# A change to a kernel

A Trainium2 kernel in raw Bass. Each change is traced through the code before it is run; then its result is given, and at the end why.

## The inputs

From the reference program:

~~~python
kernel_name = 'mk_seq_preln_d1_jaxref_r8_f338ad'
_drawn_inputs = setup_inputs
def setup_inputs(seed: int=0):
    np.random.seed(seed)
    _w = jnp.asarray
    def _L0_attn_setup():
        import jax, jax.numpy as jnp
        import numpy as np
        B, S, E, H, D = (4, 256, 128, 16, 64)
        def _large_negative_number(dtype):
            return jnp.asarray(-0.7 * jnp.finfo(dtype).max, dtype=dtype)
        key = jax.random.key(seed)
        k1, k2, k3 = jax.random.split(key, 3)
        x = jax.random.normal(k1, (B, S, E), dtype=jnp.float32)
        qkv_w = jax.random.normal(k2, (E, H, 3 * D), dtype=jnp.float32) * (1.0 / np.sqrt(E))
        qkv_b = jnp.zeros((H, 3 * D), dtype=jnp.float32)
        out_w = jax.random.normal(k3, (H, D, E), dtype=jnp.float32) * (1.0 / np.sqrt(H * D))
        out_b = jnp.zeros((E,), dtype=jnp.float32)
        return {'x': x, 'qkv_w': qkv_w, 'qkv_b': qkv_b, 'out_w': out_w, 'out_b': out_b}
    _L0_attn_in = _L0_attn_setup()
    def _L0_ffn_setup():
        import jax, jax.numpy as jnp
        import numpy as np
        TOP_K = 2
        def _ffn(x, gw, uw, dw):
            return jax.nn.silu(x @ gw.T) * (x @ uw.T) @ dw.T
        key = jax.random.key(seed)
        ks = jax.random.split(key, 8)
        w = lambda k, shape: jax.random.normal(k, shape, jnp.float32) * 0.02
        return dict(x=jax.random.normal(ks[0], (4, 256, 128), jnp.float32), gate_w=w(ks[1], (8, 128)), expert_gate=w(ks[2], (8, 352, 128)), expert_up=w(ks[3], (8, 352, 128)), expert_down=w(ks[4], (8, 128, 352)), shared_gate=w(ks[5], (352, 128)), shared_up=w(ks[6], (352, 128)), shared_down=w(ks[7], (128, 352)))
    _L0_ffn_in = _L0_ffn_setup()
    _d = {'L0_attn_x': _L0_attn_in['x'], 'L0_attn_qkv_w': _L0_attn_in['qkv_w'], 'L0_attn_qkv_b': _L0_attn_in['qkv_b'], 'L0_attn_out_w': _L0_attn_in['out_w'], 'L0_attn_out_b': _L0_attn_in['out_b'], 'L0_ffn_gate_w': _L0_ffn_in['gate_w'], 'L0_ffn_expert_gate': _L0_ffn_in['expert_gate'], 'L0_ffn_expert_up': _L0_ffn_in['expert_up'], 'L0_ffn_expert_down': _L0_ffn_in['expert_down'], 'L0_ffn_shared_gate': _L0_ffn_in['shared_gate'], 'L0_ffn_shared_up': _L0_ffn_in['shared_up'], 'L0_ffn_shared_down': _L0_ffn_in['shared_down']}
    _x0 = _d['L0_attn_x']
    _d['L0_attn_x'] = jax.random.normal(jax.random.fold_in(jax.random.key(seed), 1), (1, 2048, 128), dtype=_x0.dtype)
    del _x0
    return _d
def setup_inputs(seed=0):
    import zlib
    import numpy as np
    out = dict(_drawn_inputs(seed))
    spreads = {'L0_attn_qkv_b': (0.0, 0.1), 'L0_attn_out_b': (0.0, 0.1)}
    factors = {'L0_ffn_gate_w': 8.0,
     'L0_ffn_expert_gate': 8.0,
     'L0_ffn_expert_up': 8.0,
     'L0_ffn_expert_down': 8.0,
     'L0_ffn_shared_gate': 5.962,
     'L0_ffn_shared_up': 5.923,
     'L0_ffn_shared_down': 5.963}
    for name, (base, spread) in spreads.items():
        noise = np.random.default_rng([zlib.crc32(name.encode()), seed]).standard_normal(out[name].shape)
        drawn = base * np.exp(spread * noise) if base else spread * noise
        out[name] = jnp.asarray(drawn.astype(out[name].dtype))
    for name, factor in factors.items():
        out[name] = (out[name] * factor).astype(out[name].dtype)
    return out
~~~

## The kernel

This version passes the check below. Parts that the changes do not touch are left out, as marked.

~~~python
from contextlib import ExitStack
import concourse.bass as bass
from concourse import mybir
F32, F32R = mybir.dt.float32, mybir.dt.float32r
F16, BF16, U32 = mybir.dt.float16, mybir.dt.bfloat16, mybir.dt.uint32
ALU, ACT = mybir.AluOpType, mybir.ActivationFunctionType
AX_X = mybir.AxisListType.X
P = 128
T = 2048
BLK = 512
NB = T // BLK
NT = T // P
H, D = 16, 64
PAIRS = H // 2
VW = 2 * D + 1
GROUPS = [(b, p) for b in range(NB) for p in range(2 * (b + 1))]
NG = len(GROUPS)
PRING, STRING, BGRING = 4, 2, 2
LAG = 3
# ... lines 20 to 23 left out
EXPERTS = 8
SHARED = EXPERTS
# ... lines 26 to 29 left out
def spread(units, tasks):
    order, done = [], 0
    for k, unit in enumerate(units):
        order.append(unit)
        upto = -(-len(tasks) * (k + 1) // len(units))
        order += tasks[done:upto]
# ... lines 36 to 42 stand in the diff
        tasks = [("qk", b) for b in range(NB)] + [("v", q) for q in range(4)]
        tasks += [("max", t, c) for t in range(NT) for c in range((t + 4) // 4)]
        cost = {"qk": 1.2, "v": 0.8, "max": 0.6}
        share = [0.55 if GROUPS[n][1] == 2 * GROUPS[n][0] + 1 else 1.0 for n in range(MAX_SLOTS)]
        total = sum(cost[t[0]] for t in tasks)
        room, n = 0.0, -1
        for task in tasks:
            while room < cost[task[0]] / 2:
                n += 1
                room += total * share[n] / sum(share)
            slots[n].append(task)
            room -= cost[task[0]]
        slots[SHIFT_SLOT].append(("shift",))
    if s == 0 and not first:
        slots[3].append(("att_t", 3))
        slots[4].append(("att_y", 3))
    if s == 1:
        for b, n in ((0, 6), (1, 10), (2, 16)):
            slots[n].append(("att_t", b))
            slots[n + 1].append(("att_y", b))
    return slots
def count(slots):
    return sum(map(len, slots))
PROLOGUE = sum((s for s in background(1, False, False)), [])
PROLOGUE = [t for t in PROLOGUE if not t[0].startswith("att")]
# ... lines 68 to 70 left out
TAIL = [("att_t", 3), ("att_y", 3)]
BG_TOTAL = len(PROLOGUE) + N_FIRST + N_LOOP * (PAIRS - 2) + N_LAST + len(TAIL)
assert N_LOOP % BGRING == 0
def bg_base(i, first):
    return len(PROLOGUE) if first else (i - 1) * N_LOOP + (len(PROLOGUE) + N_FIRST)
def bg_bank(k_static):
    return k_static % BGRING
def wait(eng, sem, value):
    if not isinstance(value, int) or value > 0:
        eng.wait_ge(sem, value)
def layer_kernel(nc, x_t, qkv_w, qk_bias_in, v_bias, out_w, out_bias, gate_w_t, ffn_w, out_t):
    ctx = ExitStack()
    with ctx:
        def sb(name, shape, dtype):
            return ctx.enter_context(nc.sbuf_tensor(name, shape, dtype))
        def psum(name, shape, dtype):
            return ctx.enter_context(nc.psum_tensor(name, shape, dtype))
        def sem(name):
            return ctx.enter_context(nc.semaphore(name))
        res = sb("res", [P, T], F32)
        xn = sb("xn", [P, T], F32)
# ... lines 92 to 98 stand in the diff
        v32 = sb("v32", [P, 2, 4, D], F32)
        prob = sb("prob", [P, PRING, 2 * BLK], F32)
        p_hi = sb("p_hi", [P, PRING, 2 * BLK], F16)
        p_lo = sb("p_lo", [P, PRING, 2 * BLK], F16)
        row_max = sb("row_max", [P, NT, NB], F32)
# ... lines 104 to 111 stand in the diff
        w_raw = [sb(f"w_raw{s}", [P, 3 * D], F32) for s in range(2)]
        w_hi = [sb(f"w_hi{s}", [P, 2 * D], F32R) for s in range(2)]
        w_lo = [sb(f"w_lo{s}", [P, 2 * D], F32R) for s in range(2)]
        qk_bias = [sb(f"qk_bias{s}", [P, 1], F32) for s in range(2)]
# ... lines 116 to 127 left out
        gate_w = sb("gate_w", [P, EXPERTS], F32)
        lg = sb("lg", [P, NT, EXPERTS], F32)
        lg_max = sb("lg_max", [P, NT, 1], F32)
        pr = sb("pr", [P, NT, EXPERTS], F32)
# ... lines 132 to 135 left out
        top_w = sb("top_w", [P, NT, 2], F32)
        wsum = sb("wsum", [P, NT, 1], F32)
# ... lines 138 to 144 stand in the diff
        h_lo = sb("h_lo", [P, HRING, BLK], F32R)
        sq = prob[:, 0:2, :].rearrange("p a b -> p (a b)")
        std = prob[:, 2:4, :].rearrange("p a b -> p (a b)")
        pflat = prob[:, :, :].rearrange("p a b -> p (a b)")
# ... lines 149 to 156 stand in the diff
        pv = psum("pv", [P, 2, BLK], F32)
        pv4 = pv[:, :, 0:2 * VW].rearrange("p a (j c) -> p a j c", c=VW)
        mean_bank = [st[:, b // 2, b % 2, :] for b in range(NB)]
        y_bank = [bg[:, 0, :], bg[:, 1, :], pv[:, 0, :], pv[:, 1, :]]
        x_landed, small_landed = sem("x_landed"), sem("small_landed")
        head_w_landed = [sem(f"head_w_landed{s}") for s in range(2)]
        wo_landed, wo_hi_ready, wo_lo_ready = sem("wo_landed"), sem("wo_hi_ready"), sem("wo_lo_ready")
        w_hi_ready, w_lo_ready = sem("w_hi_ready"), sem("w_lo_ready")
        consts, pool_self = sem("consts"), sem("pool_self")
        ones_ready = sem("ones_ready")
        ln_mean, ln_centered, ln_sq, ln_var = sem("ln_mean"), sem("ln_centered"), sem("ln_sq"), sem("ln_var")
        ln_std, ln_rstd, xn_ready = sem("ln_std"), sem("ln_rstd"), sem("xn_ready")
        xn_hi_ready, xn_lo_ready = sem("xn_hi_ready"), sem("xn_lo_ready")
# ... lines 170 to 182 stand in the diff
        w_tok_landed, xw_ready, xw_hi_ready, xw_lo_ready = sem("w_tok_landed"), sem("xw_ready"), sem("xw_hi_ready"), sem("xw_lo_ready")
        e_hi_ready, e_lo_ready = sem("e_hi_ready"), sem("e_lo_ready")
# ... lines 185 to 191 stand in the diff
            if sub_on_pool(n):
                return lo_pool, G_head * pool_per_head + sum(sub_on_pool(k) for k in range(n + 1))
            return lo_dve, G_head * dve_per_head + sum(not sub_on_pool(k) for k in range(n + 1))
        def columns(n):
            b, p = GROUPS[n]
            return (256 if p == 2 * b + 1 else 0), BLK
        def ends_block(n):
            b, p = GROUPS[n]
            return p == 2 * b + 1
        def blk(b):
            return slice(b * BLK, (b + 1) * BLK)
        def tile(t):
            return slice(t * P, (t + 1) * P)
        def max_width(t, c):
            return min(BLK, P * (t + 1) - BLK * c)
        def v_quad(slot, q, lo, hi):
            return v_parts[slot][:, 4 * q:4 * q + 4, lo:hi]
        def pairs(eng, body):
            body(0, True, False)
            with eng.Fori(1, PAIRS - 1) as i:
                body(i, False, False)
            body(PAIRS - 1, False, True)
# ... lines 214 to 222 left out
        def _(sp):
            for b in range(NB):
                sp.dma_start(res[:, blk(b)], x_t[:, blk(b)]).then_inc(x_landed, 16)
            sp.dma_start(obias[:], out_bias).then_inc(small_landed, 16)
            sp.dma_start(gate_w[:], gate_w_t).then_inc(small_landed, 16)
            def head_weights(h, s):
                hs = bass.ds(h, 1)
                sp.dma_start(w_raw[s][:], qkv_w[:, hs, :].rearrange("e h d -> e (h d)")).then_inc(head_w_landed[s], 16)
                sp.dma_start(qk_bias[s][:], qk_bias_in[hs, :, :].rearrange("o p c -> (o p) c")).then_inc(head_w_landed[s], 16)
                sp.dma_start(vb[s][:], v_bias[hs, :].broadcast_to([P, D])).then_inc(head_w_landed[s], 16)
# ... lines 233 to 239 stand in the diff
            head_weights(0, 0)
            head_weights(1, 1)
            dup_and_shift(0, 0, len(PROLOGUE))
            def body(i, first, last):
                base = bg_base(i, first)
                for s in range(2):
                    h = i * 2 + s
                    tasks = sum(background(s, first, last), [])
                    sp.wait_ge(st_ready, h * NG + 1)
                    if s == 0:
                        wait(sp, wo_lo_ready, i)
                        sp.dma_start(wo_raw[:], out_w[bass.ds(i * P, P), :]).then_inc(wo_landed, 16)
# ... lines 252 to 256 left out
            pairs(sp, body)
            def expert_weights(p, s, expert):
                sp.dma_start(e_raw[s][:], ffn_w[bass.ds(expert, 1), :, :].rearrange("o p w -> (o p) w")
                             ).then_inc(e_landed[s], 16)
# ... lines 261 to 267 stand in the diff
                    return
                if not first:
                    sp.wait_ge(xw_ready, p * NB)
                sp.dma_start(w_tok[:], comb_dram[bass.ds(p, 1), :].broadcast_to([P, T])
# ... lines 272 to 274 left out
                sp.wait_ge(e_hi_ready, p + 1)
                sp.wait_ge(e_lo_ready, p + 1)
                expert_weights(p + 2, s, p + 1)
            passes(sp, body)
            for b in range(NB):
                done = (out_copied_act, out_copied_dve)[b % 2]
                sp.wait_ge(done, b // 2 + 1)
                sp.dma_start(out_t[:, blk(b)], xn[:, blk(b)]).then_inc(out_stored, 16)
            sp.wait_ge(out_stored, 16 * NB)
        @block.gpsimd
        def _(pool):
            nc.gpsimd.memset(ones_mean[:], 1.0 / P).then_inc(ones_ready, 1)
            nc.gpsimd.memset(eps[:], EPS).then_inc(consts, 1)
            nc.gpsimd.memset(p_bias[:], P_SCALE_LN).then_inc(consts, 1)
# ... lines 289 to 293 left out
            for i in (ident, ident_bf):
                nc.gpsimd.affine_select(out=i[:], in_=i[:], compare_op=ALU.not_equal, fill=1.0, base=0,
                                        pattern=[[-1, P]], channel_multiplier=1).then_inc(consts, 1)
            nc.gpsimd.affine_select(out=mask_rows[:], in_=mask_rows[:], compare_op=ALU.is_ge, fill=NEG, base=0,
                                    pattern=[[-1, P]], channel_multiplier=1).then_inc(consts, 1)
            nc.gpsimd.affine_select(out=mask_cols[:], in_=mask_cols[:], compare_op=ALU.is_ge, fill=NEG, base=0,
                                    pattern=[[1, P]], channel_multiplier=-1).then_inc(consts, 1)
            for s in range(2):
                nc.gpsimd.memset(v_parts[s][:, :, D:D + 1], 1.0).then_inc(consts, 1)
# ... lines 303 to 315 stand in the diff
                pool.wait_ge(exp_done, G + 1)
                ring = n % PRING
                a = prob[:, ring].rearrange("p (k c) -> p k c", k=2)[:, :, lo:hi]
# ... lines 319 to 335 stand in the diff
                for b in range(NB):
                    act.wait_ge(ln_centered, turn * NB + b + 1)
                    nc.scalar.activation(sq[:, blk(b)], xn[:, blk(b)], ACT.Square).then_inc(ln_sq, 1)
                for b in range(NB):
                    act.wait_ge(ln_var, turn * NB + b + 1)
                    nc.scalar.activation(std[:, blk(b)], y_bank[b], ACT.Sqrt, bias=eps[:]).then_inc(ln_std, 1)
                for b in range(NB):
                    act.wait_ge(xn_ready, turn * NB + b + 1)
                    nc.scalar.copy(xn_hi[:, blk(b)], xn[:, blk(b)]).then_inc(xn_hi_ready, 1)
            def split_head_weights(h, s, landed):
                act.wait_ge(head_w_landed[s], landed)
                nc.scalar.copy(w_hi[s][:], w_raw[s][:, 0:2 * D]).then_inc(w_hi_ready, 1)
# ... lines 348 to 365 stand in the diff
                act.wait_ge(st_ready, G + 1)
                wait(act, p_used, G - PRING + 1)
                src = st[:, n % STRING, :, lo:hi]
                o32 = prob[:, n % PRING].rearrange("p (k c) -> p k c", k=2)[:, :, lo:hi]
# ... lines 370 to 379 stand in the diff
            split_head_weights(1, 1, 48)
            for k, task in enumerate(PROLOGUE):
                background_task(task, k, bg_bank(k), 0, 0)
            def body(i, first, last):
                base, at = bg_base(i, first), bg_base(0 if first else 1, first)
                for s in range(2):
# ... lines 386 to 394 stand in the diff
                            base, at = base + 1, at + 1
                        if n == 10 and not last:
                            split_head_weights(h + 2, s, (i + 2) * 48)
                        if n == 10 and s == 0:
                            act.wait_ge(wo_landed, i * 16 + 16)
# ... lines 400 to 406 stand in the diff
            act.wait_ge(router, 1)
            nc.scalar.activation(pr[:], lg[:], ACT.Exp).then_inc(router_exp, 1)
            for b in range(NB):
                act.wait_ge(comb_t_ready, 1)
                nc.scalar.copy(comb_t[:, blk(b)], mean_bank[b][0:EXPERTS, :]).then_inc(comb_t_copied, 1)
            def expert_hi(p, s, landed):
                act.wait_ge(e_landed[s], landed)
                nc.scalar.copy(e_hi[s][:, 0:3 * FC * P], e_raw[s][:]).then_inc(e_hi_ready, 1)
            def hidden_hi(Q, q):
                act.wait_ge(h_ready, Q + 1)
                wait(act, down_done, Q - HRING + 1)
                nc.scalar.copy(h_hi[:, q % HRING], h32[q % HRING]).then_inc(h_hi_ready, 1)
            expert_hi(0, 1, 16)
            def body(p, s, first, last):
                for q in range(STEPS):
# ... lines 422 to 424 left out
                    if not (first and q == 0):
# ... lines 426 to 428 left out
                    if q == 2:
                        wait(act, down_done, p * STEPS)
                        expert_hi(p + 1, 1 - s, e_count(p, s))
                    if 3 <= q < 3 + NB:
                        b = q - 3
                        act.wait_ge(xw_ready, p * NB + b + 1)
                        nc.scalar.copy(xw_hi[1 - s][:, blk(b)], xw32[:, b % 2]).then_inc(xw_hi_ready, 1)
# ... lines 436 to 439 left out
            for b in (0, 2):
                act.wait_ge(down_done, 8 * STEPS + FC * (b + 1))
                nc.scalar.copy(xn[:, blk(b)], y_bank[b]).then_inc(out_copied_act, 1)
        @block.vector
        def _(dve):
            def layer_norm(turn):
                for b in range(NB):
                    dve.wait_ge(ln_mean, turn * NB + b + 1)
                    nc.vector.tensor_tensor(xn[:, blk(b)], res[:, blk(b)], mean_bank[b], ALU.subtract
                                            ).then_inc(ln_centered, 1)
                for b in range(NB):
                    dve.wait_ge(ln_std, turn * NB + b + 1)
                    nc.vector.reciprocal(std[:, blk(b)], std[:, blk(b)]).then_inc(ln_rstd, 1)
                    dve.wait_ge(ln_rstd, turn * NB + b + 1)
                    nc.vector.tensor_tensor(xn[:, blk(b)], xn[:, blk(b)], std[:, blk(b)], ALU.mult
                                            ).then_inc(xn_ready, 1)
                for b in range(NB):
                    dve.wait_ge(xn_hi_ready, turn * NB + b + 1)
                    nc.vector.tensor_tensor(xn_lo[:, blk(b)], xn[:, blk(b)], xn_hi[:, blk(b)], ALU.subtract
                                            ).then_inc(xn_lo_ready, 1)
            def split_head_weights(h, s):
                dve.wait_ge(w_hi_ready, h + 1)
                nc.vector.tensor_tensor(w_lo[s][:], w_raw[s][:, 0:2 * D], w_hi[s][:], ALU.subtract
                                        ).then_inc(w_lo_ready, 1)
            def background_task(task, k, bank, h, s, maxes, att):
# ... lines 465 to 477 stand in the diff
                    nc.vector.tensor_tensor(v32[:, q % 2], bg[:, bank].rearrange("p (r c) -> p r c", r=4)[:, :, D:P],
                                            vb[s][:].unsqueeze(1).broadcast_to([P, 4, D]), ALU.add
                                            ).then_inc(bg_drained, 1)
                elif task[0] == "max":
                    t, c = task[1:]
                    nc.vector.tensor_reduce(row_max[:, t, c:c + 1], bg[:, bank, 0:max_width(t, c)], AX_X,
                                            ALU.max).then_inc(bg_drained, 1)
                    if (t, c) == (NT - 1, NB - 1):
                        dve.wait_ge(bg_drained, k + 1)
                        nc.vector.tensor_reduce(neg_max[:], row_max[:], AX_X, ALU.max, negate=True
                                                ).then_inc(neg_max_ready, 1)
                elif task[0] == "shift":
# ... lines 490 to 498 stand in the diff
                                            ).then_inc(bg_drained, 1)
            def p_low(h, n):
                G = h * NG + n
# ... lines 502 to 504 left out
                a = prob[:, ring].rearrange("p (k c) -> p k c", k=2)[:, :, lo:hi]
# ... lines 506 to 522 stand in the diff
            layer_norm(0)
            dve.wait_ge(small_landed, 32)
            dve.wait_ge(consts, N_CONST)
            nc.vector.tensor_scalar(res[:], res[:], obias[:, 0:1], None, ALU.add).then_inc(res_ready, 1)
# ... lines 527 to 534 stand in the diff
                    h = i * 2 + s
                    slots = background(s, first, last)
                    for n in range(NG):
                        m = (n - LAG - 1) % NG
                        if ends_block(m) and not (first and s == 0 and m > n):
                            evacuate(h if m < n else h - 1, m, s if m < n else 1 - s)
                        m = (n - 1) % NG
                        units = [None]
                        if not sub_on_pool(m) and not (first and s == 0 and n == 0):
                            units.append((p_low, h if n else h - 1, m))
                        for item in spread(units, slots[n]):
                            if item is None:
                                continue
                            if callable(item[0]):
# ... lines 549 to 554 stand in the diff
                        if n == 10 and s == 0:
                            dve.wait_ge(wo_hi_ready, i + 1)
                            nc.vector.tensor_tensor(wo_lo[:], wo_raw[:], wo_hi[:], ALU.subtract
                                                    ).then_inc(wo_lo_ready, 1)
            pairs(dve, body)
            if not sub_on_pool(NG - 1):
                p_low(H - 1, NG - 1)
            evacuate(H - 1, NG - 1, 1)
            for k, task in zip((BG_TOTAL - 2, BG_TOTAL - 1), TAIL):
                background_task(task, k, bg_bank(k), None, None, None, PAIRS - 1)
# ... lines 565 to 571 left out
            logits = st[:, 0, 0, 0:NT * EXPERTS].rearrange("p (t e) -> p t e", e=EXPERTS)
            nc.vector.tensor_reduce(lg_max[:, :, 0], logits, AX_X, ALU.max).then_inc(router_max, 1)
            dve.wait_ge(router_max, 1)
            own(nc.vector.tensor_tensor(lg[:], logits, lg_max[:].broadcast_to([P, NT, EXPERTS]), ALU.subtract))
            dve.wait_ge(router_exp, 1)
            own(nc.vector.tensor_reduce(pr_sum[:, :, 0], pr[:], AX_X, ALU.add))
            own(nc.vector.reciprocal(pr_sum[:], pr_sum[:]))
            own(nc.vector.tensor_tensor(pr[:], pr[:], pr_sum[:].broadcast_to([P, NT, EXPERTS]), ALU.mult))
# ... lines 580 to 586 left out
            own(nc.vector.scalar_tensor_tensor(out=wsum[:, :, 0], in0=top[:, :, 0], scalar=1e-20, in1=top[:, :, 1],
                                               op0=ALU.add, op1=ALU.add))
            own(nc.vector.reciprocal(wsum[:], wsum[:]))
            own(nc.vector.tensor_tensor(top_w[:], top[:, :, 0:2], wsum[:].broadcast_to([P, NT, 2]), ALU.mult))
            for r in range(2):
                own(nc.vector.tensor_tensor(hot[:, r], iota8[:].broadcast_to([P, NT, EXPERTS]),
                                            top_atf[:, :, r:r + 1].broadcast_to([P, NT, EXPERTS]), ALU.is_equal))
                own(nc.vector.tensor_tensor(hot[:, r], hot[:, r],
                                            top_w[:, :, r:r + 1].broadcast_to([P, NT, EXPERTS]), ALU.mult))
            nc.vector.tensor_tensor(comb[:], hot[:, 0], hot[:, 1], ALU.add).then_inc(comb_ready, 1)
            def expert_lo(p, s):
                dve.wait_ge(e_hi_ready, p + 1)
                nc.vector.tensor_tensor(e_lo[s][:, 0:3 * FC * P], e_raw[s][:], e_hi[s][:, 0:3 * FC * P],
                                        ALU.subtract).then_inc(e_lo_ready, 1)
            def hidden_lo(Q, q):
                dve.wait_ge(h_hi_ready, Q + 1)
                nc.vector.tensor_tensor(h_lo[:, q % HRING], h32[q % HRING], h_hi[:, q % HRING],
                                        ALU.subtract).then_inc(h_lo_ready, 1)
            def weighted_input(p, b):
                if b == 0:
                    dve.wait_ge(w_tok_landed, p * 16 + 16)
                wait(dve, xw_lo_ready, p * NB + b - 1)
                nc.vector.tensor_tensor(xw32[:, b % 2], xn[:, blk(b)], w_tok[:, blk(b)], ALU.mult
                                        ).then_inc(xw_ready, 1)
            def weighted_lo(p, s, b):
                dve.wait_ge(xw_hi_ready, p * NB + b + 1)
                nc.vector.tensor_tensor(xw_lo[s][:, blk(b)], xw32[:, b % 2], xw_hi[s][:, blk(b)], ALU.subtract
                                        ).then_inc(xw_lo_ready, 1)
            expert_lo(0, 1)
            def body(p, s, first, last):
                for q in range(STEPS):
                    Q = p * STEPS + q
                    dve.wait_ge(silu_done, Q + 1)
                    nc.vector.tensor_tensor(h32[q % HRING], silu[q % HRING], st[:, q % 2, 1, :], ALU.mult
                                            ).then_inc(h_ready, 1)
                    if not (first and q == 0):
# ... lines 623 to 633 left out
            for b in (1, 3):
                dve.wait_ge(down_done, 8 * STEPS + FC * (b + 1))
                nc.vector.tensor_copy(xn[:, blk(b)], y_bank[b]).then_inc(out_copied_dve, 1)
        @block.tensor
        def _(pe):
# ... lines 639 to 642 left out
            def layer_norm(turn):
                for b in range(NB):
                    if turn == 0:
                        pe.wait_ge(x_landed, 16 * NB)
                    nc.tensor.matmul(mean_bank[b], ones_mean[:], res[:, blk(b)], start=True, stop=True
                                     ).then_inc(ln_mean, 1)
                for b in range(NB):
                    pe.wait_ge(ln_sq, turn * NB + b + 1)
                    nc.tensor.matmul(y_bank[b], ones_mean[:], sq[:, blk(b)], start=True, stop=True
                                     ).then_inc(ln_var, 1)
            def background_task(task, k, bank, h, s, pair):
                wait(pe, bg_drained, k - BGRING + 1)
                if task[0] == "qk":
                    b = task[1]
                    if b == 0:
                        pe.wait_ge(w_lo_ready, h + 1)
                    mm3(bg[:, bank], w_hi[s][:], w_lo[s][:], xn_hi[:, blk(b)], xn_lo[:, blk(b)], True, True
                        ).then_inc(bg_ready, 1)
                elif task[0] == "v":
                    for r in range(4):
                        mm = nc.tensor.matmul(bg[:, bank, tile(r)], xn[:, tile(4 * task[1] + r)],
                                              w_raw[s][:, D:3 * D], start=True, stop=True)
                    mm.then_inc(bg_ready, 1)
                elif task[0] == "max":
# ... lines 667 to 677 stand in the diff
                    mm.then_inc(bg_ready, 1)
                elif task[0] == "shift":
                    pe.wait_ge(neg_max_ready, h + 1)
# ... lines 681 to 693 stand in the diff
                b, p = GROUPS[n]
                lo, hi = columns(n)
                if k == 0:
                    wait(pe, exp_done, G - STRING + 1)
                if k == 0 and n == 0:
                    pe.wait_ge(shift_landed, h * 16 + 16)
                kt = 2 * p + k
# ... lines 701 to 707 stand in the diff
                    j = kt - 4 * b
                    mm = nc.tensor.matmul(st[:, n % STRING, k, tile(j)], ident_bf[:], mask_cols[:],
# ... lines 710 to 712 left out
            def p_times_v(h, s, n, k):
                b, p = GROUPS[n]
                if k == 0:
                    if n == 0:
                        pe.wait_ge(v_lo_ready, h * 4 + 4)
                    if p == 0:
                        wait(pe, pv_drained, h * NB + b)
                    pe.wait_ge(*lo_sem(h, n))
                kt = 2 * p + k
                for j in range(max(0, kt - 4 * b), 4):
                    out = pv4[:, j // 2, j % 2, :]
                    cols = slice(k * BLK + j * P, k * BLK + (j + 1) * P)
                    nc.tensor.matmul(out, p_hi[:, n % PRING, cols], v_parts[s][:, kt, :],
                                     start=(kt == 0 and j % 2 == 0), stop=False, skip_group_check=True)
                    mm = nc.tensor.matmul(out[:, 0:D + 1], p_lo[:, n % PRING, cols], v_parts[s][:, kt, 0:D + 1],
                                          start=False, stop=(kt == 4 * b + j), skip_group_check=True)
                if k == 1:
                    mm.then_inc(p_used, 1)
# ... lines 731 to 733 left out
            pe.wait_ge(consts, N_CONST)
            for k, task in enumerate(PROLOGUE):
                background_task(task, k, bg_bank(k), 0, 0, None)
            def body(i, first, last):
                base, at = bg_base(i, first), bg_base(0 if first else 1, first)
                for s in range(2):
                    h = i * 2 + s
                    slots = background(s, first, last)
                    for n in range(NG):
                        m = (n - LAG) % NG
# ... lines 744 to 746 left out
                        elif not (first and s == 0):
                            units += [(p_times_v, h - 1, 1 - s, m, 0), (p_times_v, h - 1, 1 - s, m, 1)]
                        for item in spread(units, slots[n]):
                            if callable(item[0]):
                                item[0](*item[1:])
                                continue
                            background_task(item, base, bg_bank(at), h + 1, 1 - s, i if s else i - 1)
                            base, at = base + 1, at + 1
            pairs(pe, body)
            for n in range(NG - LAG, NG):
                for k in range(2):
                    p_times_v(H - 1, 1, n, k)
            for k, task in zip((BG_TOTAL - 2, BG_TOTAL - 1), TAIL):
                background_task(task, k, bg_bank(k), None, None, PAIRS - 1)
            pe.wait_ge(bg_drained, BG_TOTAL)
            layer_norm(1)
            pe.wait_ge(xn_ready, 2 * NB)
            for t in range(NT):
                mm = nc.tensor.matmul(st[:, 0, 0, t * EXPERTS:(t + 1) * EXPERTS], xn[:, tile(t)], gate_w[:],
# ... lines 766 to 768 left out
            for t in range(NT):
                mm = nc.tensor.transpose(mean_bank[t // 4][0:EXPERTS, tile(t % 4)], comb[:, t, :], ident[:])
            mm.then_inc(comb_t_ready, 1)
            pe.wait_ge(ln_std, 2 * NB)
            for b in range(NB):
                nc.tensor.matmul(y_bank[b], ident[:], res[:, blk(b)], start=True, stop=False, skip_group_check=True)
# ... lines 775 to 782 left out
            def body(p, s, first, last):
                pe.wait_ge(e_lo_ready, p + 1)
                for q in range(STEPS):
                    Q = p * STEPS + q
                    b, c = divmod(q, FC)
                    wait(pe, h_ready, Q - 1)
                    g = slice(c * P, (c + 1) * P)
                    u = slice((FC + c) * P, (FC + c + 1) * P)
                    if not first and c == 0:
                        pe.wait_ge(xw_lo_ready, (p - 1) * NB + b + 1)
                    up_hi, up_lo = (xn_hi, xn_lo) if first else (xw_hi[s], xw_lo[s])
                    mm3(st[:, q % 2, 0, :], e_hi[s][:, g], e_lo[s][:, g], xn_hi[:, blk(b)], xn_lo[:, blk(b)],
                        True, True)
                    mm3(st[:, q % 2, 1, :], e_hi[s][:, u], e_lo[s][:, u], up_hi[:, blk(b)], up_lo[:, blk(b)],
# ... lines 797 to 805 left out
def kernel(L0_attn_x, L0_attn_qkv_w, L0_attn_qkv_b, L0_attn_out_w, L0_attn_out_b, L0_ffn_gate_w,
# ... lines 807 to 823 left out
    bias = np.asarray(L0_attn_qkv_b)
# ... lines 825 to 836 left out
    args = [nc.dram_tensor(n, a.shape, mybir.dt.from_np(a.dtype), kind="ExternalInput").ap()
            for n, a in arrays.items()]
    args.append(nc.dram_tensor("out_t", (P, T), F32, kind="ExternalOutput").ap())
# ... lines 840 to 842 left out
~~~

## The check

Each version is built for the chip and then run in the instruction-level simulator with its race detector on. The run must end, and the outputs must be finite and agree with the reference within bounds. A version can fail by a data race, a semaphore race, a deadlock, NaN or inf, wrong values, a read of memory that it has not written, or a refusal by the build. The simulator fills memory that was never written with NaN and refuses most reads of bytes that still belong to an earlier tile. The race detector takes semaphore waits and drains, with what follows from them, as order. Queue order serves between TensorE's matmuls and transposes, except in the row-tile case below; on another engine it does not order a compute instruction's write after an earlier compute instruction's read, whatever the distance. It also counts as data races, when nothing orders them, two engines on one PSUM bank and 32-partition quadrant, reads included; two matmuls from different row tiles of one tiling mode into one bank and quadrant; and two Pool instructions in which different Q7 cores both read or both write the same 16 partitions, the cores being counted from each operand's start partition. A wait on an engine's compute instruction covers its earlier compute instructions. Most reads of SBUF or PSUM bytes last written under another tensor's name are refused, padding included.

## Change 1, to the kernel above

~~~diff
--- before.py
+++ after.py
@@ -36,7 +36,7 @@
         done = upto
     return order
 def sub_on_pool(n):
-    return n % 5 != 2
+    return n % 5 not in (1, 3)
 def background(s, first, last):
     slots = [[] for _ in range(NG)]
     if not (last and s == 1):
@@ -92,7 +92,7 @@
         xn_hi = sb("xn_hi", [P, T], F32R)
         xn_lo = sb("xn_lo", [P, T], F32R)
         q_hihi = [sb(f"q_hihi{s}", [P, T], F32R) for s in range(2)]
-        k_hilo = [sb(f"k_hilo{s}", [P, T], F32R) for s in range(2)]
+        k_lohi = [sb(f"k_lohi{s}", [P, T], F32R) for s in range(2)]
         q_lo_shift = [sb(f"q_lo_shift{s}", [P, T], F32R) for s in range(2)]
         k_hi_one = [sb(f"k_hi_one{s}", [P, T], F32R) for s in range(2)]
         v_parts = [sb(f"v_parts{s}", [P, NT, VW], F16) for s in range(2)]
@@ -104,8 +104,10 @@
         neg_max = sb("neg_max", [P, NT], F32)
         shift_row = sb("shift_row", [NT, P], F32R)
         attn = sb("attn", [P, NT, 2 * D], F32)
-        pv_low = sb("pv_low", [P, 4, D], F32)
+        qk32 = sb("qk32", [P, 2, BLK], F32)
+        pv32 = sb("pv32", [P, 4, VW], F32)
         pv_sum = sb("pv_sum", [P, 4, D], F32)
+        att32 = sb("att32", [P, BLK], F32)
         rden = sb("rden", [P, 4, 1], F32)
         att_hi = sb("att_hi", [P, BLK], F32R)
         att_lo = sb("att_lo", [P, BLK], F32R)
@@ -138,7 +140,6 @@
         iota8 = sb("iota8", [P, 1, EXPERTS], F32)
         hot = sb("hot", [P, 2, NT, EXPERTS], F32)
         comb = sb("comb", [P, NT, EXPERTS], F32)
-        comb_t = sb("comb_t", [EXPERTS, T], F32)
         xw32 = sb("xw32", [P, 2, BLK], F32)
         e_raw = [sb(f"e_raw{s}", [P, 3 * FC * P], F32) for s in range(2)]
         h_hi = sb("h_hi", [P, HRING, BLK], F32R)
@@ -149,8 +150,9 @@
         silu = [pflat[:, k * BLK:(k + 1) * BLK] for k in range(HRING)]
         h32 = [pflat[:, (HRING + k) * BLK:(HRING + k + 1) * BLK] for k in range(HRING)]
         e_hi, e_lo = k_hi_one, q_lo_shift
-        xw_hi, xw_lo = q_hihi, k_hilo
+        xw_hi, xw_lo = q_hihi, k_lohi
         w_tok = attn[:, :, :].rearrange("p a b -> p (a b)")
+        comb_t = w_tok[0:EXPERTS, :]
         comb_dram = nc.dram_tensor("comb_dram", [EXPERTS, T], F32, kind="Internal").ap()
         st = psum("st", [P, STRING, 2, BLK], F32)
         bg = psum("bg", [P, BGRING, BLK], F32)
@@ -170,13 +172,14 @@
         res_ready = sem("res_ready")
         st_ready, exp_done = sem("st_ready"), sem("exp_done")
         lo_dve, lo_pool = sem("lo_dve"), sem("lo_pool")
-        p_used, pv_low_ready, pv_drained = sem("p_used"), sem("pv_low_ready"), sem("pv_drained")
+        p_used, rden_ready, pv_drained, attn_ready = sem("p_used"), sem("rden_ready"), sem("pv_drained"), sem("attn_ready")
         evac_self = sem("evac_self")
         bg_ready, bg_drained = sem("bg_ready"), sem("bg_drained")
         qk_hi_ready, qk_dup_landed = sem("qk_hi_ready"), sem("qk_dup_landed")
+        q_lo_ready, k_lo_ready = sem("q_lo_ready"), sem("k_lo_ready")
         v_hi_ready, v_lo_ready = sem("v_hi_ready"), sem("v_lo_ready")
         neg_max_ready, shift_landed = sem("neg_max_ready"), sem("shift_landed")
-        att_hi_ready = sem("att_hi_ready")
+        att_hi_ready, att_lo_ready = sem("att_hi_ready"), sem("att_lo_ready")
         logits_ready, router_max, router, router_exp, comb_ready = sem("logits_ready"), sem("router_max"), sem("router"), sem("router_exp"), sem("comb_ready")
         comb_t_ready, comb_t_copied, comb_stored = sem("comb_t_ready"), sem("comb_t_copied"), sem("comb_stored")
         e_landed = [sem(f"e_landed{s}") for s in range(2)]
@@ -185,7 +188,7 @@
         gu_ready, silu_done, h_ready = sem("gu_ready"), sem("silu_done"), sem("h_ready")
         h_hi_ready, h_lo_ready, down_done = sem("h_hi_ready"), sem("h_lo_ready"), sem("down_done")
         out_copied_act, out_copied_dve, out_stored = sem("out_copied_act"), sem("out_copied_dve"), sem("out_stored")
-        N_CONST = 13
+        N_CONST = 12
         pool_per_head = sum(sub_on_pool(n) for n in range(NG))
         dve_per_head = NG - pool_per_head
         def lo_sem(G_head, n):
@@ -233,7 +236,7 @@
             def dup_and_shift(h, s, shift_count):
                 sp.wait_ge(qk_hi_ready, h * NB + NB)
                 sp.dma_start(q_hihi[s][D:P, :].bitcast(F32), q_hihi[s][0:D, :].bitcast(F32)).then_inc(qk_dup_landed, 16)
-                sp.dma_start(k_hi_one[s][0:D, :].bitcast(F32), k_hilo[s][0:D, :].bitcast(F32)).then_inc(qk_dup_landed, 16)
+                sp.dma_start(k_hi_one[s][0:D, :].bitcast(F32), k_lohi[s][D:P, :].bitcast(F32)).then_inc(qk_dup_landed, 16)
                 sp.wait_ge(bg_drained, shift_count)
                 sp.dma_start(q_lo_shift[s][D:D + 1, :].bitcast(F32),
                              shift_row[:, :].bitcast(F32)).then_inc(shift_landed, 16)
@@ -261,7 +264,7 @@
             expert_weights(0, 1, SHARED)
             expert_weights(1, 0, 0)
             sp.wait_ge(comb_t_copied, 4)
-            sp.dma_start(comb_dram, comb_t[:]).then_inc(comb_stored, 16)
+            sp.dma_start(comb_dram, comb_t).then_inc(comb_stored, 16)
             sp.wait_ge(comb_stored, 16)
             def body(p, s, first, last):
                 if last:
@@ -303,13 +306,23 @@
             nc.gpsimd.memset(row_max[:], -3.0e38).then_inc(consts, 1)
             nc.gpsimd.iota(iota8[:, 0, :], pattern=[[1, EXPERTS]], base=0, channel_multiplier=0,
                            allow_small_or_imprecise_dtypes=True).then_inc(consts, 1)
-            nc.gpsimd.memset(pv_sum[:], 0.0).then_inc(consts, 1)
             def v_low(h, s, q):
                 pool.wait_ge(v_hi_ready, h * 4 + q + 1)
                 nc.gpsimd.tensor_tensor(v_quad(s, q, D + 1, VW), v32[:, q % 2], v_quad(s, q, 0, D),
                                         ALU.subtract).then_inc(v_lo_ready, 1)
-            for q in range(4):
-                v_low(0, 0, q)
+            def background_task(task, k, h, s, pair):
+                if task[0] == "qk":
+                    b = task[1]
+                    pool.wait_ge(qk_hi_ready, h * NB + b + 1)
+                    nc.gpsimd.tensor_tensor(q_lo_shift[s][0:D, blk(b)], qk32[0:D, b % 2], q_hihi[s][0:D, blk(b)],
+                                            ALU.subtract).then_inc(q_lo_ready, 1)
+                elif task[0] == "v":
+                    v_low(h, s, task[1])
+                elif task[0] == "att_t":
+                    pool.wait_ge(att_hi_ready, pair * NB + task[1] + 1)
+                    nc.gpsimd.tensor_tensor(att_lo[:], att32[:], att_hi[:], ALU.subtract).then_inc(att_lo_ready, 1)
+            for task in PROLOGUE:
+                background_task(task, None, 0, 0, None)
             def p_low(h, n):
                 G = h * NG + n
                 lo, hi = columns(n)
@@ -319,17 +332,30 @@
                 b = p_hi[:, ring].rearrange("p (k c) -> p k c", k=2)[:, :, lo:hi]
                 o = p_lo[:, ring].rearrange("p (k c) -> p k c", k=2)[:, :, lo:hi]
                 nc.gpsimd.tensor_tensor(o, a, b, ALU.subtract).then_inc(lo_pool, 1)
+            def normalise(h, s, n):
+                b = GROUPS[n][0]
+                B = h * NB + b
+                pool.wait_ge(rden_ready, B + 1)
+                nc.gpsimd.tensor_tensor(pv_sum[:], pv32[:, :, 0:D], pv32[:, :, D + 1:VW], ALU.add
+                                        ).then_inc(evac_self, 1)
+                pool.wait_ge(evac_self, B + 1)
+                nc.gpsimd.tensor_tensor(attn[:, 4 * b:4 * b + 4, s * D:(s + 1) * D], pv_sum[:],
+                                        rden[:].broadcast_to([P, 4, D]), ALU.mult).then_inc(attn_ready, 1)
             def body(i, first, last):
                 for s in range(2):
                     h = i * 2 + s
                     slots = background(s, first, last)
                     for n in range(NG):
                         for task in slots[n]:
-                            if task[0] == "v":
-                                v_low(h + 1, 1 - s, task[1])
+                            background_task(task, None, h + 1, 1 - s, i if s else i - 1)
+                        m = (n - LAG - 1) % NG
+                        if ends_block(m) and not (first and s == 0 and m > n):
+                            normalise(h if m < n else h - 1, s if m < n else 1 - s, m)
                         if sub_on_pool(n):
                             p_low(h, n)
             pairs(pool, body)
+            normalise(H - 1, 1, NG - 1)
+            background_task(TAIL[0], None, None, None, PAIRS - 1)
         @block.scalar
         def _(act):
             def layer_norm(turn):
@@ -348,18 +374,16 @@
             def background_task(task, k, bank, h, s):
                 if task[0] == "qk":
                     b = task[1]
-                    act.wait_ge(bg_ready, k + 1)
-                    nc.scalar.activation(q_hihi[s][0:D, blk(b)], bg[0:D, bank], ACT.Identity,
-                                         bias=qk_bias[s][0:D, :])
-                    nc.scalar.activation(k_hilo[s][0:D, blk(b)], bg[D:P, bank], ACT.Identity,
-                                         bias=qk_bias[s][D:P, :]).then_inc(qk_hi_ready, 1)
+                    act.wait_ge(bg_drained, k + 1)
+                    nc.scalar.copy(q_hihi[s][0:D, blk(b)], qk32[0:D, b % 2])
+                    nc.scalar.copy(k_lohi[s][D:P, blk(b)], qk32[D:P, b % 2]).then_inc(qk_hi_ready, 1)
                 elif task[0] == "v":
                     q = task[1]
                     act.wait_ge(bg_drained, k + 1)
                     nc.scalar.copy(v_quad(s, q, 0, D), v32[:, q % 2]).then_inc(v_hi_ready, 1)
                 elif task[0] == "att_t":
-                    act.wait_ge(bg_ready, k + 1)
-                    nc.scalar.copy(att_hi[:], bg[:, bank]).then_inc(att_hi_ready, 1)
+                    act.wait_ge(bg_drained, k + 1)
+                    nc.scalar.copy(att_hi[:], att32[:]).then_inc(att_hi_ready, 1)
             def exps(h, n):
                 G = h * NG + n
                 lo, hi = columns(n)
@@ -370,10 +394,6 @@
                 o16 = p_hi[:, n % PRING].rearrange("p (k c) -> p k c", k=2)[:, :, lo:hi]
                 nc.scalar.activation(o32, src, ACT.Exp, bias=p_bias[:], scale=D ** -0.5)
                 nc.scalar.activation(o16, src, ACT.Exp, bias=p_bias[:], scale=D ** -0.5).then_inc(exp_done, 1)
-            def evacuate(h, n):
-                act.wait_ge(p_used, h * NG + n + 1)
-                nc.scalar.copy(pv_low[:].rearrange("p (a j) d -> p a j d", a=2),
-                               pv4[:, :, :, D + 1:VW]).then_inc(pv_low_ready, 1)
             act.wait_ge(consts, N_CONST)
             layer_norm(0)
             split_head_weights(0, 0, 48)
@@ -386,9 +406,6 @@
                     h = i * 2 + s
                     slots = background(s, first, last)
                     for n in range(NG):
-                        m = (n - LAG - 1) % NG
-                        if ends_block(m) and not (first and s == 0 and m > n):
-                            evacuate(h if m < n else h - 1, m)
                         exps(h, n)
                         for task in slots[n]:
                             background_task(task, base, bg_bank(at), h + 1, 1 - s)
@@ -400,7 +417,6 @@
                             wait(act, bg_drained, base)
                             nc.scalar.copy(wo_hi[:], wo_raw[:]).then_inc(wo_hi_ready, 1)
             pairs(act, body)
-            evacuate(H - 1, NG - 1)
             k = BG_TOTAL - 2
             background_task(TAIL[0], k, bg_bank(k), None, None)
             layer_norm(1)
@@ -465,13 +481,10 @@
                 dve.wait_ge(bg_ready, k + 1)
                 if task[0] == "qk":
                     b = task[1]
-                    dve.wait_ge(qk_hi_ready, h * NB + b + 1)
-                    nc.vector.scalar_tensor_tensor(out=q_lo_shift[s][0:D, blk(b)], in0=bg[0:D, bank],
-                                                   scalar=qk_bias[s][0:D, :], in1=q_hihi[s][0:D, blk(b)],
-                                                   op0=ALU.add, op1=ALU.subtract)
-                    nc.vector.scalar_tensor_tensor(out=k_hilo[s][D:P, blk(b)], in0=bg[D:P, bank],
-                                                   scalar=qk_bias[s][D:P, :], in1=k_hilo[s][0:D, blk(b)],
-                                                   op0=ALU.add, op1=ALU.subtract).then_inc(bg_drained, 1)
+                    wait(dve, q_lo_ready, h * NB + b - 1)
+                    wait(dve, k_lo_ready, h * NB + b - 1)
+                    nc.vector.tensor_scalar(qk32[:, b % 2], bg[:, bank], qk_bias[s][:, 0:1], None, ALU.add
+                                            ).then_inc(bg_drained, 1)
                 elif task[0] == "v":
                     q = task[1]
                     wait(dve, v_lo_ready, h * 4 + q - 1)
@@ -490,9 +503,8 @@
                     wait(dve, shift_landed, h * 16)
                     nc.vector.tensor_copy(shift_row[:], bg[0:NT, bank, 0:P]).then_inc(bg_drained, 1)
                 elif task[0] == "att_t":
-                    dve.wait_ge(att_hi_ready, att * NB + task[1] + 1)
-                    nc.vector.tensor_tensor(att_lo[:], bg[:, bank], att_hi[:], ALU.subtract
-                                            ).then_inc(bg_drained, 1)
+                    wait(dve, att_lo_ready, att * NB + task[1])
+                    nc.vector.tensor_copy(att32[:], bg[:, bank]).then_inc(bg_drained, 1)
                 elif task[0] == "att_y":
                     b = task[1]
                     nc.vector.tensor_tensor(res[:, blk(b)], res[:, blk(b)], bg[:, bank], ALU.add
@@ -506,17 +518,23 @@
                 b = p_hi[:, ring].rearrange("p (k c) -> p k c", k=2)[:, :, lo:hi]
                 o = p_lo[:, ring].rearrange("p (k c) -> p k c", k=2)[:, :, lo:hi]
                 nc.vector.tensor_tensor(o, a, b, ALU.subtract).then_inc(lo_dve, 1)
+            def key_low(h, s, b):
+                dve.wait_ge(qk_hi_ready, h * NB + b + 1)
+                nc.vector.tensor_tensor(k_lohi[s][0:D, blk(b)], qk32[D:P, b % 2], k_lohi[s][D:P, blk(b)],
+                                        ALU.subtract).then_inc(k_lo_ready, 1)
+            def after(h, s, task, queue):
+                if queue:
+                    key_low(h, s, queue.pop())
+                if task[0] == "qk":
+                    queue.append(task[1])
             def evacuate(h, n, s):
                 b = GROUPS[n][0]
                 B = h * NB + b
-                dve.wait_ge(pv_low_ready, B + 1)
-                nc.vector.reciprocal(rden[:].rearrange("p (a j) o -> p a j o", a=2), pv4[:, :, :, D:D + 1])
-                nc.vector.tensor_tensor(pv_sum[:].rearrange("p (a j) d -> p a j d", a=2), pv4[:, :, :, 0:D],
-                                        pv_low[:].rearrange("p (a j) d -> p a j d", a=2), ALU.add
-                                        ).then_inc(evac_self, 1)
-                dve.wait_ge(evac_self, B + 1)
-                nc.vector.tensor_tensor(attn[:, 4 * b:4 * b + 4, s * D:(s + 1) * D], pv_sum[:],
-                                        rden[:].broadcast_to([P, 4, D]), ALU.mult).then_inc(pv_drained, 1)
+                wait(dve, attn_ready, B)
+                dve.wait_ge(p_used, h * NG + n + 1)
+                nc.vector.tensor_copy(pv32[:].rearrange("p (a j) c -> p a j c", a=2), pv4).then_inc(pv_drained, 1)
+                dve.wait_ge(pv_drained, B + 1)
+                nc.vector.reciprocal(rden[:], pv32[:, :, D:D + 1]).then_inc(rden_ready, 1)
             for s in range(2):
                 nc.vector.memset(k_hi_one[s][D:D + 1, :].bitcast(F32), 1.0).then_inc(consts, 1)
             dve.wait_ge(x_landed, 16 * NB)
@@ -527,8 +545,10 @@
             dve.wait_ge(res_ready, 1)
             split_head_weights(0, 0)
             split_head_weights(1, 1)
+            queue = []
             for k, task in enumerate(PROLOGUE):
                 background_task(task, k, bg_bank(k), 0, 0, None, None)
+                after(0, 0, task, queue)
             def body(i, first, last):
                 base, at = bg_base(i, first), bg_base(0 if first else 1, first)
                 for s in range(2):
@@ -549,6 +569,7 @@
                                 item[0](*item[1:])
                                 continue
                             background_task(item, base, bg_bank(at), h + 1, 1 - s, None, i if s else i - 1)
+                            after(h + 1, 1 - s, item, queue)
                             base, at = base + 1, at + 1
                         if n == 10 and not last:
                             split_head_weights(h + 2, s)
@@ -667,11 +688,13 @@
                     t, c = task[1:]
                     if (t, c) == (0, 0):
                         pe.wait_ge(qk_dup_landed, h * 32 + 32)
+                        pe.wait_ge(q_lo_ready, h * NB + NB)
+                        pe.wait_ge(k_lo_ready, h * NB + NB)
                     width = max_width(t, c)
                     wide = max(256, width)
                     diagonal = c == t // 4
                     mm = nc.tensor.matmul(bg[:, bank, 0:wide], q_hihi[s][:, tile(t)],
-                                          k_hilo[s][:, c * BLK:c * BLK + wide], start=True, stop=not diagonal)
+                                          k_lohi[s][:, c * BLK:c * BLK + wide], start=True, stop=not diagonal)
                     if diagonal:
                         mm = nc.tensor.matmul(bg[:, bank, width - P:width], ident_bf[:], mask_rows[:],
                                               start=False, stop=True)
@@ -681,13 +704,13 @@
                     nc.tensor.transpose(bg[0:NT, bank, 0:P], neg_max[:], ident[:]).then_inc(bg_ready, 1)
                 elif task[0] == "att_t":
                     b = task[1]
-                    pe.wait_ge(pv_drained, (pair * 2 + 1) * NB + b + 1)
+                    pe.wait_ge(attn_ready, (pair * 2 + 1) * NB + b + 1)
                     for r in range(4):
                         mm = nc.tensor.transpose(bg[:, bank, tile(r)], attn[:, 4 * b + r, :], ident[:])
                     mm.then_inc(bg_ready, 1)
                 elif task[0] == "att_y":
                     pe.wait_ge(wo_lo_ready, pair + 1)
-                    pe.wait_ge(bg_drained, k)
+                    pe.wait_ge(att_lo_ready, pair * NB + task[1] + 1)
                     mm3(bg[:, bank], wo_hi[:], wo_lo[:], att_hi[:], att_lo[:], True, True).then_inc(bg_ready, 1)
             def scores(h, s, n, k):
                 G = h * NG + n
@@ -701,7 +724,7 @@
                 out = st[:, n % STRING, k, lo:hi]
                 q = slice(b * BLK + lo, b * BLK + hi)
                 diagonal = kt >= 4 * b
-                nc.tensor.matmul(out, k_hilo[s][:, tile(kt)], q_hihi[s][:, q], start=True, stop=False)
+                nc.tensor.matmul(out, k_lohi[s][:, tile(kt)], q_hihi[s][:, q], start=True, stop=False)
                 mm = nc.tensor.matmul(out, k_hi_one[s][0:D + 1, tile(kt)], q_lo_shift[s][0:D + 1, q],
                                       start=False, stop=not diagonal)
                 if diagonal:
~~~

### Trace

1. Hunks in order.
   - `sub_on_pool` changes its residues.
   - `k_hilo` becomes `k_lohi`; `xw_lo` follows.
   - `pv_low` goes; `qk32`, `pv32` and `att32` are new.
   - `comb_t` becomes `w_tok[0:EXPERTS, :]`, a view of `attn`.
   - Semaphores `rden_ready`, `attn_ready`, `q_lo_ready`, `k_lo_ready` and `att_lo_ready` are added; `pv_low_ready` goes.
   - `N_CONST` goes from 13 to 12 and the Pool memset of `pv_sum` goes.
   - SP: the source of the `k_hi_one` DMA is now `k_lohi[s][D:P]`.
   - Pool: gains `background_task` (qk, v, att_t) and `normalise`, with a new order inside a slot.
   - ACT: hi copies read `qk32` and `att32` after `bg_drained`; its `evacuate` goes.
   - DVE: drains bg into `qk32` and `att32`; gains `key_low`, `after` and a shorter `evacuate`.
   - PE: new waits before `max`, `att_t` and `att_y`.

2. Split of `p_low`. NG = 2+4+6+8 = 20. Residues 0, 2 and 4 now go to Pool: 12 per head, leaving 8 for DVE. `pool_per_head` and `dve_per_head` are computed, so `lo_sem` follows. Step n=19 has 19%5=4, so Pool takes it and DVE's `if not sub_on_pool(NG - 1)` is skipped. One const increment is removed and the constant drops by one; the counts agree.

3. Operand layout of q and k. `k_lohi` rows D:P hold k hi and rows 0:D hold k lo; `q_hihi` holds q hi twice. Their product is q_hi·k_lo + q_hi·k_hi. The second matmul uses k hi in `k_hi_one[0:D]`, copied from `k_lohi[D:P]`, against q lo. The sum is unchanged. `key_low` reads two SBUF inputs that both start at partition 64, so they share a quadrant, as the Trainium skill asks of VectorE inputs. Pool's new operands are all SBUF; PSUM is closed to that engine and none is named.

4. Is `qk32[:, b % 2]` overwritten early? The write for b waits for `q_lo_ready >= h*NB + b - 1` and the same on `k_lo_ready`. For b=2, h=0 that is 1, met by the subtractions of b=0. For b=0, h=1 it is 3, met by b=2 of head 0. Each subtraction waited for `qk_hi_ready`, so the ACT copies are covered. `after` runs: qk0 queues 0; qk1 issues `key_low(0)`; qk2 issues `key_low(1)`; qk3 issues `key_low(2)`; the following task issues `key_low(3)`. Thus qk3's wait for 2 is met by something already issued. No cycle arises here, and `max` (0,0) waits for all four of each.

5. Evacuation. DVE `evacuate` waits for `attn_ready >= B`, then `p_used`, copies `pv4` to `pv32`, waits for its own `pv_drained`, and writes `rden`. Pool waits for `rden_ready >= B+1`, adds, waits for `evac_self`, multiplies, and raises `attn_ready`. Rewrites of `pv32` and `rden` come after the previous `attn_ready`, so these bytes are guarded. `pv_sum` is rewritten only after a `rden_ready` that itself followed that `attn_ready`; closed.

6. `comb_t` over `attn`: ACT writes it after `comb_t_ready`, a PE increment later than every transpose of `attn`. The store waits for `comb_t_copied` 4, and the broadcast into `w_tok` follows `comb_stored` 16 on SP. The bytes carry the name `attn` throughout. Ordered.

7. Can Pool's in-order queue be made to wait on its own later work? The body of one slot is:
   - `for task in slots[n]: background_task(...)`
   - `m = (n - LAG - 1) % NG`, then `normalise(...)` if `ends_block(m)`
   - `p_low(h, n)` if Pool owns it.

   Blocks end at m = 1, 5, 11, 19. With LAG=3 their `normalise` calls fall in slots 5, 9, 15 and, for m=19, slot 23%20 = 3 of the next head.
   The att_t tasks sit in slot 6 (b=0), 10 (b=1) and 16 (b=2) when s=1, each one slot after its `normalise`. The line `if s == 0 and not first: slots[3].append(("att_t", 3))` puts block 3's task in slot 3, the same slot as `normalise` for m=19.

8. That slot by hand, at the first trip of the loop: i=1, s=0, h=2, n=3, so pair = i-1 = 0.
   - Pool first meets the att_t task: `pool.wait_ge(att_hi_ready, pair * NB + task[1] + 1)`, which is 0+3+1 = 4.
   - The fourth `att_hi_ready` increment is ACT's copy of `att32`, after `act.wait_ge(bg_drained, k + 1)` for this task.
   - That `bg_drained` is DVE's copy into `att32`, after `bg_ready` k+1.
   - That `bg_ready` comes from PE's transposes, after `pe.wait_ge(attn_ready, (pair * 2 + 1) * NB + b + 1)` = 4+3+1 = 8.
   - `attn_ready` is raised once per `normalise`. Head 0 gives 4. Head 1 blocks 0, 1 and 2 (slots 5, 9, 15 of s=1) bring 7. The eighth is `normalise(1, 1, 19)`, which Pool issues in this slot after the task loop.

   So Pool waits on ACT, ACT on DVE, DVE on PE, and PE on a Pool instruction behind the blocked wait.

9. Could another increment free it? `attn_ready` is raised only in `normalise`, and the call after `pairs` comes after all loop trips. `att_hi_ready` is raised only by the ACT att_t branch, and 4 needs the fourth att_t; slots 6, 10 and 16 of the first pair supply three. `bg_drained` and `bg_ready` are single in-order streams per task. Semaphore order on a GpSimd queue is strict FIFO by the Trainium skill, so the multiply cannot overtake the wait. After the loop, `normalise(H - 1, 1, NG - 1)` precedes `TAIL[0]`, so among the block-3 `att_t` tasks the tail's alone has the workable order.

10. Remaining places. `att_lo` is rewritten only after `att_hi_ready`, which follows the drained att_y of the previous block. `q_lo_shift[1-s]` is rewritten only behind `qk_hi_ready`, itself behind a PE matmul later than the old scores. The rewrite of `qk_bias` is issued in left-out lines; ACT no longer reads it and DVE's read still precedes `bg_drained`. No race shows before the second pair.

11. Weighing. The rotation of `qk32`, the alias of `comb_t` and the evacuation handshake close on their own waits. The cycle in slot 3 is fixed by program order and exact counts, so it occurs on every schedule, once pair 0 (heads 0 and 1) is done and head 2 reaches n=3. The forecast is that the run stops there, with Pool waiting on `att_hi_ready` 4 and PE on `attn_ready` 8.

Verdict before the run: it deadlocks (chance of passing: 3 in 100).

### Result

The version deadlocked.

~~~text
DeadlockException: Deadlock detected!
simulate(): machine quiescent with 15 timeline(s) still parked — deadlock:
  Core 0: ACT waits for DVE, DVE waits for PE, PE waits for PL, PL waits for ACT.
  The program has branches, so an instruction said to be still to come may never run.
  Core 0: ACT is stuck at I-1090 (TensorCopy, kernel.py:386): bg_drained (Sem132) is 160 and must be >= 161. DVE I-2578 (TensorScalarPtr, kernel.py:486) adds 1 on each pass of its loop, and DVE is stuck in that loop at I-8796; 164 more instructions would add to it.
  Core 0: DVE is stuck at I-8796 (FusedRegOps, just before kernel.py:507): bg_ready (Sem131) is 160 and must be >= 161. PE I-5264 (Matmult, kernel.py:663) adds 1 on each pass of its loop, and PE is stuck in that loop at I-5416; 164 more instructions would add to it.
  Co
~~~

## Trying a fix

Steps 7 and 8 found this cycle. ACT's `bg_drained` 161 and DVE's `bg_ready` 161, both at 160, fit the block-3 `att_t`; the PE and PL figures are cut off. Pool must issue `normalise` before that slot's tasks, matching DVE's order of `evacuate`.

~~~diff
--- before.py
+++ after.py
@@ -347,9 +347,9 @@
                     slots = background(s, first, last)
                     for n in range(NG):
-                        for task in slots[n]:
-                            background_task(task, None, h + 1, 1 - s, i if s else i - 1)
                         m = (n - LAG - 1) % NG
                         if ends_block(m) and not (first and s == 0 and m > n):
                             normalise(h if m < n else h - 1, s if m < n else 1 - s, m)
+                        for task in slots[n]:
+                            background_task(task, None, h + 1, 1 - s, i if s else i - 1)
                         if sub_on_pool(n):
                             p_low(h, n)
~~~

In slot 3 `normalise` needs only `rden_ready`, from a DVE `evacuate` at the head of the slot, itself fed by P times V of slot 2. The eighth `attn_ready` then precedes the wait for `att_hi_ready` 4. Semaphore totals and tensors stay unchanged. The risk is a fault in the later pairs or the expert passes that the deadlock hid; the printed handshakes there close, so passing is likely. Chance of passing: 87 in 100.

The patched version passed the check.

The run confirms that issuing `normalise` first ends the deadlock and that nothing later fails; the patched version was not run on a chip. The patch cures the fault and keeps the whole change. In slots 3, 5, 9 and 15 any Pool tasks of the slot now stand behind the wait for `rden_ready`, wherever `normalise` is called. One word is too strong: "needs only `rden_ready`" omits `pool.wait_ge(evac_self, B + 1)`, which Pool's own add meets.

## Why change 1 failed

An engine whose queue runs in order must issue a producer before it waits on anything that other engines derive from it. The rule rests on the code's program order and on the strict FIFO that the Trainium skill gives for GpSimd. Before the change, `evacuate` on ACT and DVE stood ahead of the slot's tasks, PE waited on `pv_drained`, and Pool had no att_t. A chip would hang as well (not run).

The trace in hindsight. Steps 7 and 8 decided the case and hold. The recounts hold too: 12 Pool and 8 DVE subtractions per head, and three `att_hi_ready` before the fourth. The patched version also runs clean with the `qk32` rotation, the `comb_t` alias and the evacuation waits unchanged, which agrees with steps 4 to 6 in the simulator. The `qk_bias` remark in step 10 rested on left-out lines, as it said.

To carry over. When work moves to another engine's in-order queue, check in every slot, including the ones that wrap into the next head, that the queue issues a producer before it waits on anything derived from that producer through other engines.
